# A change to a kernel

A Trainium2 kernel in raw Bass. Each change is traced through the code before it is run; then its result is given, and at the end why.

## The inputs

From the reference program:

~~~python
kernel_name = 'mk_seq_postln_d1_jaxref_r4_95e708'
~~~

The reference program's inputs, by name, type and shape:

~~~text
L0_attn_x: float32 [8, 512, 256]
L0_attn_Wq: float32 [256, 256]
L0_attn_bq: float32 [256]
L0_attn_Wk: float32 [256, 256]
L0_attn_bk: float32 [256]
L0_attn_Wv: float32 [256, 256]
L0_attn_bv: float32 [256]
L0_attn_Wo: float32 [256, 256]
L0_attn_bo: float32 [256]
L0_attn_head_mask: float32 [16]
L0_ffn_wq: float32 [256, 256]
L0_ffn_wk: float32 [256, 256]
L0_ffn_wv: float32 [256, 256]
L0_ffn_wo: float32 [256, 256]
L0_ffn_w_router: float32 [256, 8]
L0_ffn_wg: float32 [8, 256, 704]
L0_ffn_wu: float32 [8, 256, 704]
L0_ffn_wd: float32 [8, 704, 256]
L0_ffn_g1: float32 [256]
L0_ffn_g2: float32 [256]
~~~

## The kernel

This version passes the check below. Parts that the changes do not touch are left out, as marked.

~~~python
from contextlib import ExitStack, contextmanager
import numpy as np
import concourse.bass as bass
from concourse import mybir
ALU = mybir.AluOpType
ACT = mybir.ActivationFunctionType
AX = mybir.AxisListType
F32 = mybir.dt.float32
F16 = mybir.dt.float16
BF16 = mybir.dt.bfloat16
I32 = mybir.dt.int32
ds = bass.ds
P = 128
B, S, D = 8, 512, 256
H, DH = 16, 16
T = B * S
QT = S // P
NT = T // P
KD = D // P
G, HG = 4, 4
E, F = 8, 704
FT = (F + P - 1) // P
FR = F - (FT - 1) * P
SLOT = 256
MT = 2 * T // SLOT + E - 1
SPARE = MT * SLOT
HI = SPARE // P
WP = E * D * F // P // B
LN_EPS, RMS_EPS = 1e-5, 1e-6
NEG = -1.0e30
class Tensors:
    pass
@contextmanager
def stage_semaphores(nc, prefix):
    handles = []
    def sem(name):
        handles.append(nc.alloc_semaphore(name=prefix + name))
        return handles[-1]
    yield sem
    nc.clear_and_free_semaphores(handles)
    nc.all_engine_barrier()
def setup(nc, t, w_in, router_in, first_in, row_in, vec_in):
    with ExitStack() as ctx:
        sem = ctx.enter_context(stage_semaphores(nc, ""))
        w32 = ctx.enter_context(nc.sbuf_tensor("w32", [P, 8, KD, D], F32))
        r32 = ctx.enter_context(nc.sbuf_tensor("r32", [P, KD, E], F32))
        scale = ctx.enter_context(nc.sbuf_tensor("w_scale", [P, 8, KD], F32))
        bv_wide = ctx.enter_context(nc.sbuf_tensor("bv_wide", [P, 2, KD, P], F16))
        ps_bias = ctx.enter_context(nc.psum_tensor("ps_bias", [P, D], F32))
        loaded, filled, scaled, split_hi, split_lo = map(sem, (
            "setup_loaded", "setup_filled", "weight_scale_ready", "weights_hi", "weights_lo"))
        w_loaded = [sem(f"weight_loaded{j}") for j in range(9)]
        others_loaded, bias_mm = sem("others_loaded"), sem("bias_mm")
        bv_hi, bv_lo, bias_out = sem("bv_hi"), sem("bv_lo"), sem("bias_out")
        block = ctx.enter_context(nc.Block())
        mask_loaded, mask_scaled = sem("mask_loaded"), sem("mask_scaled")
        def by_dim(x, o):
            return x[:, o * P // 2:(o + 1) * P // 2].rearrange("p (d i) -> p d i", i=4)
        def by_head(x, o):
            return x.rearrange("p (i o d) -> p o d i", o=2, d=DH)[:, o]
        @block.sync
        def _(sync):
            for dst, src in first_in:
                sync.dma_start(dst, src, allow_slow_non_contiguous=True).then_inc(loaded, 16)
            for j, w in enumerate(w_in):
                if j == 3:
                    for dst, src in row_in:
                        sync.dma_start(dst, src, allow_slow_non_contiguous=True).then_inc(mask_loaded, 16)
                sync.dma_start(w32[:, j], w.rearrange("(k p) n -> p k n", p=P)).then_inc(w_loaded[j], 16)
            sync.dma_start(r32[:], router_in.rearrange("(k p) n -> p k n", p=P)).then_inc(w_loaded[8], 16)
            for dst, src in vec_in:
                sync.dma_start(dst, src, allow_slow_non_contiguous=True).then_inc(others_loaded, 16)
            sync.wait_ge(others_loaded, 16 * len(vec_in))
            sync.wait_ge(bias_out, 3)
        @block.gpsimd
        def _(pool):
            pool.memset(t.ident32[:], 0.0).then_inc(filled, 1)
            pool.memset(t.mask_qk[:], 0.0).then_inc(filled, 1)
            pool.memset(t.mask_kq[:], 0.0).then_inc(filled, 1)
            pool.wait_ge(filled, 3)
# ... lines 81 to 93 stand in the diff
            pe.wait_ge(split_lo, 8)
            pe.wait_ge(bv_hi, KD)
            pe.wait_ge(bv_lo, KD)
            n = 0
            for wh, bh in ((0, 0), (1, 0), (0, 1)):
                for k in range(KD):
                    mm = pe.matmul(ps_bias[:], bv_wide[:, bh, k], t.w_proj[:, 3, wh, k], start=n == 0, stop=n == 5)
                    n += 1
            mm.then_inc(bias_mm, 1)
        @block.vector
        def _(vector):
            vector.memset(scale[:], 1.0).then_inc(scaled, 1)
            vector.wait_ge(scaled, 1)
            vector.memset(scale[:, 0], DH ** -0.5).then_inc(scaled, 1)
            vector.wait_ge(loaded, 16 * len(first_in))
            vector.tensor_scalar(scale[:, 4], t.g1[:], DH ** -0.5, None, ALU.mult).then_inc(scaled, 1)
            for j in (5, 6):
                vector.tensor_copy(scale[:, j], t.g1[:]).then_inc(scaled, 1)
            vector.tensor_scalar(t.bq[:], t.bq[:], DH ** -0.5, None, ALU.mult).then_inc(scaled, 1)
            vector.wait_ge(scaled, 6)
            vector.wait_ge(mask_loaded, 16 * len(row_in))
            vector.tensor_copy(scale[:, 3], t.head_mask[:]).then_inc(mask_scaled, 1)
            for k in range(KD):
                wide = t.bv[:, k:k + 1].broadcast_to([P, P])
                vector.tensor_copy(bv_wide[:, 0, k], wide).then_inc(bv_hi, 1)
                vector.wait_ge(bv_hi, k + 1)
                vector.tensor_tensor(bv_wide[:, 1, k], wide, bv_wide[:, 0, k], ALU.subtract).then_inc(bv_lo, 1)
            vector.wait_ge(mask_scaled, 1)
            for j in range(8):
                for k in range(KD):
                    n = j * KD + k + 1
                    vector.wait_ge(split_hi, n)
                    if j in (0, 1, 4, 5):
                        for c, o in ((0, 0), (0, 1), (1, 0), (1, 1)):
                            part = slice(c * P, (c + 1) * P)
                            low = vector.scalar_tensor_tensor(
                                by_dim(t.w_proj[:, j, 1, k, part], o), by_head(w32[:, j, k, part], o),
                                scale[:, j, k:k + 1], by_dim(t.w_proj[:, j, 0, k, part], o), ALU.mult, ALU.subtract)
                        low.then_inc(split_lo, 1)
                    else:
                        vector.scalar_tensor_tensor(t.w_proj[:, j, 1, k], w32[:, j, k], scale[:, j, k:k + 1],
                                                    t.w_proj[:, j, 0, k], ALU.mult, ALU.subtract).then_inc(split_lo, 1)
            for k in range(KD):
                vector.wait_ge(split_hi, 8 * KD + k + 1)
                vector.tensor_tensor(t.w_router[:, 1, k], r32[:, k], t.w_router[:, 0, k],
                                     ALU.subtract).then_inc(split_lo, 1)
            vector.wait_ge(split_lo, 9 * KD)
            vector.wait_ge(bias_mm, 1)
            vector.wait_ge(others_loaded, 16 * len(vec_in))
            vector.tensor_tensor(t.bo[:], ps_bias[:], t.bo[:], ALU.add).then_inc(bias_out, 1)
            for first in (0, P // 2):
                low_dims = slice(first, first + P // 4)
                vector.tensor_scalar(t.sin[low_dims], t.sin[low_dims], -1.0, None, ALU.mult).then_inc(bias_out, 1)
        @block.scalar
        def _(act):
            act.wait_ge(scaled, 6)
            for j in range(8):
                act.wait_ge(w_loaded[j], 16)
                if j == 3:
                    act.wait_ge(mask_scaled, 1)
                for k in range(KD):
                    if j in (0, 1, 4, 5):
                        for c, o in ((0, 0), (0, 1), (1, 0), (1, 1)):
                            part = slice(c * P, (c + 1) * P)
                            high = act.activation(by_dim(t.w_proj[:, j, 0, k, part], o),
                                                  by_head(w32[:, j, k, part], o), ACT.Copy, scale=scale[:, j, k:k + 1])
                        high.then_inc(split_hi, 1)
                    else:
                        act.activation(t.w_proj[:, j, 0, k], w32[:, j, k], ACT.Copy,
                                       scale=scale[:, j, k:k + 1]).then_inc(split_hi, 1)
            act.wait_ge(w_loaded[8], 16)
            for k in range(KD):
                act.activation(t.w_router[:, 0, k], r32[:, k], ACT.Copy).then_inc(split_hi, 1)
            act.wait_ge(split_hi, 9 * KD)
def attention_tensors(nc, ctx, t):
    sb = lambda n, s, d: ctx.enter_context(nc.sbuf_tensor(n, s, d))
    t.ident_bf = sb("ident_bf", [P, P], BF16)
    t.mask_qk, t.mask_kq = sb("mask_qk", [P, HG, P], BF16), sb("mask_kq", [P, HG, P], BF16)
    t.cos, t.sin = sb("rope_cos", [P, S], F32), sb("rope_sin", [P, S], F32)
    t.w_proj = sb("w_proj", [P, 8, 2, KD, D], F16)
# ... lines 174 to 177 left out
def attention_layers(nc, t, xT_dram, x_dram, x1_dram, matrices):
# ... lines 179 to 187 left out
    at = lambda u, kt: 0 if kt % 2 == 0 else width(u, kt - 1)
# ... lines 189 to 214 left out
    with ExitStack() as ctx:
# ... lines 216 to 218 left out
        ps = lambda n, s, d: ctx.enter_context(nc.psum_tensor("a_" + n, s, d))
# ... lines 220 to 231 left out
        probs = sb("probs", [P, 2, HG, 2 * S], F32)
# ... lines 233 to 249 left out
        ps_s, ps_m = ps("ps_s", [P, 3, S], F32), ps("ps_m", [P, 3, S], F32)
# ... lines 251 to 254 left out
        swapped, cos_out, sin_out, rope_out, qk_hi, qk_lo = map(sem, (
            "swapped", "cos_out", "sin_out", "rope_out", "qk_hi", "qk_lo"))
# ... lines 257 to 266 left out
        part_stored, squared, x_summed, n_out, filled, power_set = map(sem, (
            "part_stored", "squared", "x_summed", "n_out", "filled", "power_set"))
# ... lines 269 to 272 left out
        def score_items(u, quarter):
            if not causal(u):
                return [("whole", 2 * (quarter % 2) + i % 2, 2 * (quarter // 2) + i // 2) for i in range(4)]
            return ((("first", 0, 0), ("first", 1, 0), ("diagonal", 1, 0), ("first", 2, 0)),
                    (("first", 3, 0), ("second", 0, 1), ("diagonal", 0, 0), ("second", 1, 1)),
# ... lines 278 to 281 left out
        def _(sync):
# ... lines 283 to 294 left out
            def swap(h):
                if half(h) and causal(h // 2):
# ... lines 297 to 301 left out
                    for d, s in ((0, m), (m, 0), (2 * m, 3 * m), (3 * m, 2 * m)):
                        sync.dma_start(q_swap[d:d + m], q32[s:s + m, h % 2]).then_inc(swapped, 16)
# ... lines 304 to 308 left out
            def load_qk(h):
                if not half(h):
                    return
                if h == 0:
                    sync.wait_ge(filled, 1)
# ... lines 314 to 316 left out
                for o in range(2):
                    src = qk_dram[h].rearrange("f (o d i) s -> o d f (i s)", o=2, i=4)[o]
                    for n, (q_part, k_part) in enumerate(((0, 3), (0, 2), (1, 2))):
                        first = o * P // 2 + n * DH
                        sync.dma_start(qkx[first:first + DH, :, h % 4].rearrange("p w i s -> p w (i s)"),
                                       src[:, q_part:k_part + 1:k_part - q_part]).then_inc(qk_loaded[h % 4], 16)
            def load_rows(h):
                if half(h):
                    emptied_piece(sync, "rows", h // 2, h % 2)
                    for o in range(2):
                        first = o * P // 2 + 3 * DH
                        sync.dma_start(qkx[first:first + 1, 0, h % 4], rows[4 * o:4 * o + 4, h % 2]
# ... lines 329 to 426 left out
        def _(pool):
# ... lines 428 to 435 left out
            def turn_half(h):
                if half(h) and causal(h // 2):
                    k = h - NH // 2
                    pool.wait_ge(swapped, 64 * (k + 1))
# ... lines 440 to 522 left out
            for i, value in enumerate((-0.5, LN_EPS, RMS_EPS, -1.0)):
# ... lines 524 to 551 left out
        def _(pe):
# ... lines 553 to 582 left out
            def turn_x(u, hl):
                pe.wait_ge(x_loaded, 16 * (u + 1))
                for k in range(KD):
                    for q in range(QT):
                        first = hl * D + k * P
                        mm = pe.transpose(ps_x16[:, k * S + q * P:k * S + (q + 1) * P],
                                          x_parts[:, q, first:first + P], t.ident16[:])
# ... lines 590 to 631 left out
                if piece is None:
                    return
                kind, u, k = piece
                if numbers[piece] > 0:
                    pe.wait_ge(piece_out, numbers[piece])
                if kind == "qk":
                    project(u, k)
                elif kind == "v":
                    project_v(u, k)
                elif kind == "turn":
                    turn_x(u, k)
                elif kind == "rows":
                    turn_maxima(u, k)
                elif kind == "out":
                    project_out(u, k)
                elif kind == "parts":
                    turn_parts(u, k)
                else:
                    route(u)
            def where(n, j):
                o, i = j % 2, 2 * (n % 2) + j // 2
                first = o * P // 2
                return first, (n // 2) % 4, i
            def free_score(n, number):
                h = n // 2
                if number == items(n):
                    pe.wait_ge(rows_loaded[h % 4], 32 * (h // 4 + 1))
                if number >= 3:
                    pe.wait_ge(exp_out, number - 2)
            def free_maximum(n, number):
                h = n // 2
                if number == items(n):
                    pe.wait_ge(qk_loaded[h % 4], 96 * (h // 4 + 1))
                if number >= 3:
                    pe.wait_ge(max_out, number - 2)
            def product(out, n, j, kt, q0, start=True, stop=True, q1=S):
                first, r, pair = where(n, j)
                return pe.matmul(out, kx[first:first + 49, r, pair, kt * P:(kt + 1) * P],
                                 qx[first:first + 49, r, pair, q0:q1], start=start, stop=stop)
            def dot(out, n, j, q, k0, k1, start=True, stop=True):
                first, r, pair = where(n, j)
                return pe.matmul(out, qx[first:first + 48, r, pair, q * P:(q + 1) * P],
                                 kx[first:first + 48, r, pair, k0:k1], start=start, stop=stop)
            def score(n, quarter, i):
                u = n // G
                if not group(n) or i >= len(score_items(u, quarter)):
                    return
                kind, j, k = score_items(u, quarter)[i]
                if kind == "diagonal":
                    return
                number = items(n) + scores_before(u, quarter) + i
                bank = number % 3
                free_score(n, number)
                if kind == "whole":
                    mm = product(ps_s[:, bank], n, j, k, 0)
                elif kind == "first":
                    mm = product(ps_s[:, bank, 0:3 * P], n, j, 0, P)
                else:
                    w = S - (k + 1) * P
                    for a in range(2):
                        mm = product(ps_s[:, bank, a * w:(a + 1) * w], n, 2 * a + j, k, (k + 1) * P)
                mm.then_inc(scores_mm, 1)
            def maximum(n, quarter, i):
                if group(n) and plain(n // G):
                    number = items(n) + 4 * quarter + i
                    free_maximum(n, number)
                    dot(ps_m[:, number % 3], n, (1, 0, 3, 2)[i], quarter, 0, S).then_inc(max_mm, 1)
            def causal_maximum(n, quarter, i):
                if not (group(n) and causal(n // G)):
                    return
                number = items(n) + 3 * quarter + i
                free_maximum(n, number)
                bank, o = number % 3, (1, 0, 0, 1)[quarter]
                if i == 0:
                    q = 2 - quarter // 2
                    for a in range(2):
                        mm = dot(ps_m[:, bank, a * q * P:(a + 1) * q * P], n, 2 * a + o, q, 0, q * P)
                else:
                    mm = dot(ps_m[:, bank, 0:3 * P], n, 2 * (quarter // 2) + o, 3, 0, 3 * P)
                mm.then_inc(max_mm, 1)
# ... lines 712 to 730 stand in the diff
                        kt = 2 * k + a // 2
                        scored = product(ps_s[:, s_bank, part], n, 2 * (a % 2) + o, kt, kt * P,
                                         start=False, stop=a == 3, q1=(kt + 1) * P)
                    if maximum_here:
                        q, j = 2 * (quarter // 2) + a // 2, 2 * (a % 2) + m_half
                        found = dot(ps_m[:, m_bank, part], ahead, j, q, q * P, (q + 1) * P, start=False, stop=a == 3)
                if score_here:
                    scored.then_inc(scores_mm, 1)
                if maximum_here:
                    found.then_inc(max_mm, 1)
            def weigh(n, kt):
                if not group(n):
                    return
                u, g = n // G, n % G
                pe.wait_ge(exp_out, items(n) + 8 if kt < 2 else items(n + 1))
                if kt == 0:
                    emptied_piece(pe, "v", u, 1)
                    if n > 0:
                        pe.wait_ge(o_out, n)
                w, first = width(u, kt), at(u, kt)
                for j in range(HG):
                    mm = pe.matmul(ps_o[32 * j:32 * (j + 1), S - w:S], v_one[:, u % 2, kt, g * HG + j, :],
                                   probs[:, kt // 2, j, first:first + w], start=kt == 0, stop=kt == QT - 1)
                mm.then_inc(pv_mm, 1)
            for n in range(FIRST, LAST):
                for quarter in range(4):
                    for i in range(2):
                        score(n, quarter, i)
                        maximum(n + 3, quarter, i)
                        if i == 0:
                            causal_maximum(n + 3, quarter, 0)
                    a_piece(n, quarter)
                    diagonals(n, n + 3, quarter)
                    for i in range(2, 4):
                        score(n, quarter, i)
                        maximum(n + 3, quarter, i)
                        if i == 3:
                            causal_maximum(n + 3, quarter, 2)
                    if quarter < 2:
                        weigh(n - 1, 2 + quarter)
                    else:
                        weigh(n, quarter - 2)
        @block.scalar
        def _(act):
            def move_qk(u, c):
                h, w = 2 * u + c // 2, c % 2
                filled_piece(act, "qk", u, c)
                if h >= 2:
                    act.wait_ge(qk_lo, h - 1)
                if causal(u):
                    act.activation(q32[:, h % 2, w], ps_x[:], ACT.Copy).then_inc(piece_out, 1)
                else:
                    bias = (t.bk if w else t.bq)[:, c // 2:c // 2 + 1]
                    act.activation(q32[:, h % 2, w], ps_x[:], ACT.Identity, bias=bias).then_inc(piece_out, 1)
            def move_v(u, i):
                filled_piece(act, "v", u, i)
                if u >= 2:
                    act.wait_ge(pv_mm, 16 * (u - 1))
                else:
                    act.wait_ge(filled, 2)
                act.activation(v_one[:, u % 2, 2 * i:2 * i + 2, :, 0:DH],
                               ps_x[:].rearrange("p (k h d) -> p k h d", k=2, d=DH), ACT.Copy).then_inc(piece_out, 1)
            def move_rows(u, c):
                h = 2 * u + c
                filled_piece(act, "rows", u, c)
                if h >= 2:
                    act.wait_ge(rows_loaded[(h - 2) % 4], 32 * ((h - 2) // 4 + 1))
                act.activation(rows[:, h % 2], ps_x16[0:8, 0:S], ACT.Copy).then_inc(piece_out, 1)
            def move_x(u):
                filled_piece(act, "turn", u, 0)
                filled_piece(act, "v", u - 2, 1)
                act.activation(xT[:, u % 2, 0].rearrange("p k s -> p (k s)"), ps_x16[:], ACT.Copy).then_inc(piece_out, 1)
            def move_parts(u):
                filled_piece(act, "parts", u, 0)
                if causal(u - 1):
                    filled_piece(act, "logits", u - 1, 0)
                act.activation(nT[:, 0].rearrange("p k s -> p (k s)"), ps_x16[:], ACT.Copy).then_inc(piece_out, 1)
            def empty_piece(n, i):
                piece = piece_at(n, i)
                if piece is None:
# ... lines 811 to 822 left out
            def exponential(n, quarter, i):
# ... lines 824 to 834 left out
                src = ps_s[:, number % 3]
                if kind == "whole":
                    dst = probs[:, k // 2, j, (k % 2) * S:(k % 2 + 1) * S]
                elif kind == "first":
                    src, dst = src[:, 0:3 * P], probs[:, 0, j, P:S]
                elif kind == "diagonal":
                    gap = at(u, 2 * k + 1)
                    dst = probs[:, k, j:HG:2, 0:2 * gap].rearrange("p j (k q) -> p k j q", k=2)[:, :, :, 0:P]
                    src = src.rearrange("p (k j q) -> p k j q", k=2, j=2)
                else:
                    w, first = S - (k + 1) * P, at(u, k) + P
                    src = src[:, 0:2 * w].rearrange("p (j q) -> p j q", j=2)
                    dst = probs[:, k // 2, j:HG:2, first:first + w]
# ... lines 848 to 906 left out
        def _(vector):
# ... lines 908 to 913 left out
            def row_max(n, quarter, i):
                if group(n) and plain(n // G):
# ... lines 916 to 920 left out
                    take(n, number, shift_max[:, (n // 2) % 2, quarter, j % 2, pair:pair + 1], ps_m[:, number % 3])
            def causal_row_max(n, quarter, i):
# ... lines 923 to 927 left out
                if i == 0:
                    q = 2 - quarter // 2
                    take(n, number, neg_off[:, s, q, o, pair:pair + 2],
                         ps_m[:, bank, 0:2 * q * P].rearrange("p (j k) -> p j k", j=2))
                elif i == 1:
                    q = 2 * (quarter // 2)
                    take(n, number, neg_max[:, s, q:q + 2, 1 - o, pair:pair + 2],
                         ps_m[:, bank].rearrange("p (q j k) -> p q j k", q=2, j=2))
                else:
                    pair += quarter // 2
                    take(n, number, neg_off[:, s, 3, o, pair:pair + 1], ps_m[:, bank, 0:3 * P])
# ... lines 939 to 1025 left out
            vector.memset(kx, 1.0).then_inc(filled, 1)
            vector.memset(v_one[:], 1.0).then_inc(filled, 1)
            vector.memset(neg_off[:], -NEG).then_inc(filled, 1)
            vector.wait_ge(filled, 3)
# ... lines 1030 to 1075 left out
def load_experts(sync, t, experts):
    for e in experts:
# ... lines 1078 to 1085 left out
        for hl in range(2):
            down = t.w_dram[2][hl][e]
            sync.dma_start(t.w_down[:, e, hl, 0:FT - 1],
                           down[0:(FT - 1) * P].rearrange("(k p) n -> p k n", p=P)).then_inc(t.down_loaded, 16)
            sync.dma_start(t.w_down[0:FR, e, hl, FT - 1], down[(FT - 1) * P:F]).then_inc(t.down_loaded, 16)
def route_tokens(nc, t):
    with ExitStack() as ctx:
        sem = ctx.enter_context(stage_semaphores(nc, "r_"))
        sb = lambda n, s, d: ctx.enter_context(nc.sbuf_tensor("r_" + n, s, d))
        ps = lambda n, s, d: ctx.enter_context(nc.psum_tensor("r_" + n, s, d))
# ... lines 1096 to 1101 left out
        both = sb("both", [P, NT, E], F32)
        gap, e_gap, one_more = sb("gap", [P, NT], F32), sb("e_gap", [P, NT], F32), sb("one_more", [P, NT], F32)
        earlier, ones = sb("earlier", [P, P], F32), sb("ones", [P, P], F32)
# ... lines 1105 to 1109 left out
        before, row = sb("before", [P, E, NT], F32), sb("row", [P, NT, E], F32)
# ... lines 1111 to 1136 left out
        def _(pool):
            iota = lambda out, pattern, base, mult: pool.iota(
                out, pattern, base=base, channel_multiplier=mult,
# ... lines 1140 to 1150 left out
            pool.affine_select(out=earlier[:], in_=ones[:], pattern=[[1, P]], compare_op=ALU.is_gt, fill=0.0,
                               base=0, channel_multiplier=-1).then_inc(made, 1)
# ... lines 1153 to 1168 left out
        def _(pe):
# ... lines 1170 to 1176 left out
            for v, values in enumerate((by_tile, by_row)):
# ... lines 1178 to 1186 left out
        def _(vector):
# ... lines 1188 to 1196 left out
            for c in range(2):
# ... lines 1198 to 1202 left out
                if c == 0:
                    chained(vector.scalar_tensor_tensor(flat(left[:]), flat(chosen[:, 0]), NEG, flat(source[:]),
# ... lines 1205 to 1225 left out
            chained(vector.tensor_tensor(row[:], ps_c[:, 0].rearrange("p (k e) -> p k e", e=E),
                                         before[:].rearrange("p e k -> p k e"), ALU.add))
            for c in range(2):
                chained(vector.tensor_tensor(mine[:], row[:], chosen[:, c], ALU.mult))
# ... lines 1230 to 1254 left out
def expert_tiles(nc, t):
    with ExitStack() as ctx:
# ... lines 1257 to 1259 left out
        ps = lambda n, s, d: ctx.enter_context(nc.psum_tensor("e_" + n, s, d))
# ... lines 1261 to 1328 left out
        def _(pe):
# ... lines 1330 to 1355 left out
            def down(r, s):
# ... lines 1357 to 1373 left out
            def tile(r, s, before, following):
# ... lines 1375 to 1379 left out
                if before is not None:
                    down(*before)
# ... lines 1382 to 1393 left out
            down(LAST + 1, 0)
# ... lines 1395 to 1425 left out
        def _(vector):
# ... lines 1427 to 1430 left out
            def tile(r, s, before):
                for i in range(FG):
                    c = s * FG + i
                    bank, turns = c % 2, r * FG + c // 2
                    parts = [(P, slice(0, 2))] if i < FG - 1 else [(P, slice(0, 1)), (FR, slice(1, 2))]
# ... lines 1436 to 1442 left out
                    for rows, m in parts:
                        f = slice(2 * i + m.start, 2 * i + m.stop)
# ... lines 1445 to 1457 left out
def combine(nc, t, out):
    with ExitStack() as ctx:
# ... lines 1460 to 1469 left out
        first, summed, stat_out, aggregated, power, mid_out, rstd_out, shift_out, done = map(sem, (
            "first", "summed", "stat_out", "aggregated", "power", "mid_out", "rstd_out", "shift_out", "done"))
# ... lines 1472 to 1488 left out
        def _(pool):
            for i, value in enumerate((-0.5, LN_EPS, -1.0)):
# ... lines 1491 to 1504 left out
        def _(vector):
            def weigh(b, s, k):
                vector.wait_ge(loaded[s], k * 32 + 32)
                vector.wait_ge(done, before_last(b) * QT)
                for c, ready in enumerate((first, summed)):
                    for q in range(QT):
                        w = t.weight[:, :, ds(b * QT + q, 1)]
                        if c == 1:
                            vector.wait_ge(first, b * QT + (q + 1))
# ... lines 1514 to 1536 left out
def feed_forward_kernel(nc, a, out):
    with ExitStack() as top:
# ... lines 1539 to 1544 left out
        t.w_dram = [[dram(f"w_{name}_{hl}", [E, *shape], F16) for hl in ("hi", "lo")]
                    for name, shape in (("gate", (D, F)), ("up", (D, F)), ("down", (F, D)))]
# ... lines 1547 to 1550 left out
        with ExitStack() as ctx:
            attention_tensors(nc, ctx, t)
            row = lambda x: x.rearrange("(o n) -> o n", o=1).broadcast_to([P, x.shape[0]])
            head_columns = lambda dst, src: [
                (dst[o * P // 2:(o + 1) * P // 2], src.rearrange("(i o d) k -> o d i k", o=2, d=DH)[o]) for o in range(2)]
            setup(nc, t, [a["A_W" + k] for k in "qkvo"] + [a["F_w" + k] for k in "qkvo"], a["w_router"],
# ... lines 1557 to 1561 left out
                  [*head_columns(t.bk, a["bk"]), (t.g2[:, 0], row(a["g2"])), (t.bo[:], row(a["bo"])),
                   *[(x[first:first + P // 2], a[n][0:DH].rearrange("e (o s) -> e o s", o=1).broadcast_to([DH, 4, S]))
                     for x, n in ((t.cos, "cos"), (t.sin, "sin")) for first in (0, P // 2)]])
# ... lines 1565 to 1602 left out
~~~

## The check

Each version is built for the chip and then run in the instruction-level simulator with its race detector on. The run must end, and the outputs must be finite and agree with the reference within bounds. A version can fail by a data race, a semaphore race, a deadlock, NaN or inf, wrong values, a read of memory that it has not written, or a refusal by the build. The simulator fills memory that was never written with NaN and refuses most reads of bytes that still belong to an earlier tile.

## Change 1, to the kernel above

~~~diff
--- before.py
+++ after.py
@@ -81,13 +81,18 @@
             pool.affine_select(out=t.ident32[:], in_=t.ident32[:], pattern=[[-1, P]], compare_op=ALU.not_equal,
                                fill=1.0, base=0, channel_multiplier=1).then_inc(filled, 1)
             for i in range(HG):
-                for x, along, down in ((t.mask_qk, -1, 1), (t.mask_kq, 1, -1)):
-                    pool.affine_select(out=x[:, i], in_=x[:, i], pattern=[[along, P]], compare_op=ALU.is_ge,
-                                       fill=NEG, base=0, channel_multiplier=down).then_inc(filled, 1)
-            pool.wait_ge(filled, 12)
+                pool.affine_select(out=t.mask_kq[:, i], in_=t.mask_kq[:, i], pattern=[[1, P]], compare_op=ALU.is_ge,
+                                   fill=NEG, base=0, channel_multiplier=-1).then_inc(filled, 1)
+            for j, (first, row) in enumerate(((0, P // 2), (P // 2, 0))):
+                pool.wait_ge(filled, 8 + HG * j)
+                for i in range(HG):
+                    x = t.mask_qk[first:first + P // 2, i]
+                    pool.affine_select(out=x, in_=x, pattern=[[-1, P]], compare_op=ALU.is_ge,
+                                       fill=NEG, base=row, channel_multiplier=1).then_inc(filled, 1)
+            pool.wait_ge(filled, 16)
             pool.tensor_copy(t.ident16[:], t.ident32[:]).then_inc(filled, 1)
             pool.tensor_copy(t.ident_bf[:], t.ident32[:]).then_inc(filled, 1)
-            pool.wait_ge(filled, 14)
+            pool.wait_ge(filled, 18)
         @block.tensor
         def _(pe):
             pe.wait_ge(split_hi, 8)
@@ -712,19 +717,24 @@
             def diagonals(n, ahead, quarter):
                 score_here = group(n) and causal(n // G)
                 maximum_here = group(ahead) and causal(ahead // G)
-                mask = lambda x: x.rearrange("p i q -> p (i q)")
+                halves = (slice(0, P // 2), slice(P // 2, P))
+                def masked(out, mask, swapped):
+                    for c in range(2):
+                        r = halves[c ^ swapped]
+                        pe.matmul(out[halves[c]], t.ident_bf[r, r], mask[r].rearrange("p i q -> p (i q)"),
+                                  start=True, stop=False)
                 if score_here:
                     i = 2 if quarter < 2 else 1
                     kind, o, k = score_items(n // G, quarter)[i]
                     number = items(n) + scores_before(n // G, quarter) + i
                     s_bank = number % 3
                     free_score(n, number)
-                    pe.matmul(ps_s[:, s_bank], t.ident_bf[:], mask(t.mask_kq[:]), start=True, stop=False)
+                    masked(ps_s[:, s_bank], t.mask_kq[:], 0)
                 if maximum_here:
                     number = items(ahead) + 3 * quarter + 1
                     m_bank, m_half = number % 3, (0, 1, 1, 0)[quarter]
                     free_maximum(ahead, number)
-                    pe.matmul(ps_m[:, m_bank], t.ident_bf[:], mask(t.mask_qk[:]), start=True, stop=False)
+                    masked(ps_m[:, m_bank], t.mask_qk[:], 1)
                 for a in range(4):
                     part = slice(a * P, (a + 1) * P)
                     if score_here:
~~~

### Trace

1. The diff, hunk by hunk.
- Hunk 1 (setup, GpSimd): `mask_kq` gets its own loop with unchanged arguments. `mask_qk` is built in two 64-partition halves with `base=row`, (first, row) = (0, 64) and (64, 0), behind a new `pool.wait_ge(filled, 8 + HG * j)`. The final waits on `filled` go from 12 to 16 and from 14 to 18.
- Hunk 2 (`diagonals`, TensorE): each full mask matmul becomes two matmuls, K = 64, M = 64, N = 512, writing partition halves of `ps_s[:, s_bank]` or `ps_m[:, m_bank]`. `swapped` is 0 for `ps_s` and 1 for `ps_m`. It reads `t.ident_bf`, `t.mask_kq` and `t.mask_qk`.

2. The count on `filled`. Three memsets give 3, and `pool.wait_ge(filled, 3)` follows. The identity select gives 4. Four `mask_kq` selects give 8. For j = 0 the wait is for 8, which needs every increment issued so far. Four selects give 12. For j = 1 the wait is 8 + 4 = 12, again the full count. Four more give 16, matching `wait_ge(filled, 16)`. Two copies give 18. The old code had 4 + 8 = 12 and 14, so the same arithmetic reproduces its constants. No wait can be met by a different set of increments, and none is unreachable.

3. GpSimd neighbours. The Trainium skill, "GPSIMD Engine Reference", warns that consecutive Pool instructions are no barrier between cores. Each in-place select reads bytes written by a memset, and `wait_ge(filled, 3)` closes that. The eight `mask_qk` selects touch disjoint (half, i) regions. The copies read `ident32`, written at count 4, behind the wait for 16. The selects start at partitions 0 and 64 and cover 64 partitions in SBUF, bf16 on both sides. Every byte of `mask_qk` is still written, first by the memset.

4. Contents of `mask_qk`. The old predicate was p − x ≥ 0: keep 0 where key column x ≤ query row p, else `NEG`. Question: does the channel index count from the start of the slice or from partition 0? The Trainium skill does not say.
- First half, first = 0, base 64: both readings give 64 + p − x, so partitions 0–63 hold logical rows 64–127.
- Second half, first = 64, base 0: with a slice-relative index c, partition 64 + c holds c − x, logical rows 0–63. With an absolute index it holds rows 64–127 again.
The relative reading gives a mask with its halves exchanged, which is what `swapped = 1` expects. Under the absolute reading query rows 0–63 would see 64 further keys in the row maximum. That maximum is subtracted as a shift through row 48 of `product`, the scores are still masked by `mask_kq`, and `v_one` carries the ones for the denominator. The shift would largely cancel. This point does not decide the forecast.

5. Values of `masked` for `ps_s`, `swapped` = 0.
- c = 0: r = 0:64. `out[0:64] = ident[0:64, 0:64].T @ mask_kq[0:64]`, logical rows 0–63.
- c = 1: r = 64:128. `out[64:128] = ident[64:128, 64:128].T @ mask_kq[64:128]`, rows 64–127.
Both identity blocks are 64×64 identities. `lhsT` and `rhs` share a start partition. N = 4·128 = 512 fp32, exactly one 2 KiB bank. The result equals the old single matmul.

6. Values for `ps_m`, `swapped` = 1.
- c = 0: r = 64:128. `out[0:64]` receives partitions 64–127 of `mask_qk`, logical rows 0–63 under the relative reading.
- c = 1: r = 0:64. `out[64:128]` receives partitions 0–63, logical rows 64–127.
This also reproduces the old mask. The parameter `swapped` shadows the semaphore of that name only inside `masked`, and `c ^ swapped` works on the integers 0 and 1.

7. Written-bits with two `start=True` in one bank. Question: does the second clear what the first set? The Trainium skill, "PSUM — Partial Sum Buffer", states that a first matmul clears bits over the bank only on the quadrants it writes. c = 0 covers quadrants 0 and 1, and c = 1 covers quadrants 2 and 3. Each clears its own quadrants and sets all 512 columns there. The later `product(... start=False)` and `dot(... start=False)` write 128 partitions × 128 columns and find the bits set, so they add. This suspicion is closed.

8. Row tiles and banks among TensorE neighbours. The same page quotes the rule that different column tiles may share a bank, but different row tiles may not access one bank at the same time, and software has to synchronise them. Its measured error is for the same bank and quadrant. The Trainium skill, "TensorE: Matmul & The Clock Gate", takes the row tile from the operands' start partition, and says matmuls in different row groups run concurrently even though they start and end in program order. The sequence in one `diagonals` call with both flags set:
- M1: rows 0–63, `ps_s` bank, partitions 0–63.
- M2: rows 64–127, same bank, partitions 64–127.
- waits in `free_maximum` on `qk_loaded` and `max_out`.
- M3: rows 64–127, `ps_m` bank, partitions 0–63.
- M4: rows 0–63, same bank, partitions 64–127.
- a = 0: `product` into `ps_s`, then `dot` into `ps_m`, each on all 128 partitions.
M1/M2 and M3/M4 are different row tiles in one bank with no wait between them, though on disjoint quadrants.

9. The overlap with the accumulating matmuls. `where` gives `first = (j % 2) * 64`. In `product` j = `2 * (a % 2) + o`, so the rows are o·64 to o·64 + 48. From `score_items`, quarter 0 has ("diagonal", 1, 0), o = 1, and quarter 1 has ("diagonal", 0, 0), o = 0. In `dot` the rows start at `m_half`·64, with `m_half` = 0, 1, 1, 0.
- Quarter 0, `dot`: rows 0–47. M3 used rows 64–127 and wrote partitions 0–63, columns 0–511, of the same bank. The `dot` at a = 0 adds into partitions 0–127, columns 0–127. That is a different row tile on the same bytes.
- Quarter 1, `dot`: rows 64–111. M4, on rows 0–63, wrote partitions 64–127 of those columns.
- Quarter 0, `product`: rows 64–112 against M1 on rows 0–63, sharing partitions 0–63.
- Quarter 1, `product`: rows 0–48 against M2 on rows 64–127, sharing partitions 64–127.
Either parity conflicts with one of the two halves. The old mask matmul occupied all 128 rows, so it shared rows with every later `product` and `dot` and could not overlap them in the array.

10. Is there an ordering line? None of M1–M4 carries `then_inc`. The waits of `free_maximum` concern DMA loads and VectorE reads. The first causal trip has `ahead` = n + 3 causal while n is not, so `score_here` is false. The sequence is then M3, M4, `dot`, with no instruction between. With `m_half` = 0 at quarter 0, M3 (rows 64–127), M4 (rows 0–63) and the `dot` (rows 0–47) all target one bank. The `dot` shares rows with M4 but not with M3, whose quadrants 0 and 1 it writes. At quarter 1 the `dot` follows M4 directly on disjoint rows and the same quadrants 2 and 3. The bodies of `causal` and `group` are left out, and a causal group must exist for `diagonals` to act at all.

11. Weighing. Semaphore counts, initialisation, operand legality, written-bits and values close in steps 2 to 7, with the channel-index question of step 4 at most a late and mild effect. The fault in steps 9 and 10 lies in the instruction stream itself and is there on every schedule: TensorE writes from disjoint row tiles into the same bank and quadrants, with nothing ordering them. It is met at the first causal `diagonals` call, before any output is compared. The forecast is a PSUM bank conflict reported as a data race.

Verdict before the run: it fails with a data race (chance of passing: 14 in 100).

### Result

The version passed the check. It also gave the right result on a Trainium2 chip.

## Why change 1 passed

A near version failed with a data race:

~~~text
RaceCondition: Serialization hazard (Pool instruction with Q7 core 4 reading SBUF partitions 64-79 then Pool instruction with Q7 core 0 reading SBUF partitions 64-79): the earlier instruction is Pool instruction #10 and engine Pool is only synchronized with Pool instructions through #7 when the current instruction issues; two Q7 cores both reading, or both writing, the same 16 SBUF partitions at the same time can corrupt data and hang the Pool engine (seen on trn2 hardware). Make the Pool engine wait for the earlier instruction's completion before it issues the current one.
Earlier instruction:
[cut]
~~~

From that version to this one:

~~~diff
--- before.py
+++ after.py
@@ -84,5 +84,7 @@
                 pool.affine_select(out=t.mask_kq[:, i], in_=t.mask_kq[:, i], pattern=[[1, P]], compare_op=ALU.is_ge,
                                    fill=NEG, base=0, channel_multiplier=-1).then_inc(filled, 1)
-                for first, row in ((0, P // 2), (P // 2, 0)):
+            for j, (first, row) in enumerate(((0, P // 2), (P // 2, 0))):
+                pool.wait_ge(filled, 8 + HG * j)
+                for i in range(HG):
                     x = t.mask_qk[first:first + P // 2, i]
                     pool.affine_select(out=x, in_=x, pattern=[[-1, P]], compare_op=ALU.is_ge,
~~~

The exposed place was the select on `t.mask_qk[first:first + P // 2, i]` with `first` = 64. The deciding rule comes from the near version's message: two Q7 cores must not both read, or both write, the same 16 SBUF partitions at once. On trn2 this has been seen to corrupt data and hang the engine, as the message says; the near version was not run on a chip.

Core 4 reading partitions 64-79 fits a 128-partition select, and core 0 reading them fits the slice that starts at 64.

The near version interleaved the half selects with the `mask_kq` selects, with no wait between `pool.wait_ge(filled, 3)` and `pool.wait_ge(filled, 16)`. The message says Pool was synchronized through #7, likely the last memset. The earlier instruction, #10, is likely the select on `t.mask_kq[:, i]` for i = 0, and the later one the first upper-half select.

`pool.wait_ge(filled, 8 + HG * j)` closes this. The count 8 is 3 memsets, 1 identity select and 4 `mask_kq` selects, so every full-width select has finished before any half select. The wait for 12 precedes the upper half. `pool.wait_ge(filled, 16)` keeps the full-width copies behind it. A version with only one of the two loop waits was not run. The original `setup` had only 128-partition selects, so there each partition stayed with one core.

The trace in hindsight. Step 8 is true but incomplete where it says "Its measured error is for the same bank and quadrant." The PSUM page reports that error for different row tiles of one tiling mode, and the step dropped the qualifier. Step 8 is wrong to list a wait on `qk_loaded`: in `diagonals`, `number` is `items(ahead) + 3 * quarter + 1`, never `items(ahead)`, so `free_maximum` can reach only its `max_out` wait there. Steps 9 to 11 then assumed that disjoint rows alone mean overlapping writes.

The printed shapes differ. `masked` issues 64-row, 64-column matmuls, while `product` and `dot` use 49 or 48 rows by 128 columns, likely another tiling mode. Within one `diagonals` call, same-shape pairs in one bank are M1/M2 and M3/M4 on disjoint quadrants, or `product` and `dot` calls whose rows stay fixed by `o` or `m_half`. Step 11's fault "on every schedule" is false: the passing version has this sequence, the detector reported nothing, and the chip result was right.

Step 3 checked bytes only and never asked which core serves the slice at 64. Step 2's counts are right but never asked what the new wait protects.

To carry over. When a change mixes GpSimd instructions on a slice starting at partition 64 with 128-partition ones, check for a completion wait between them even if the tensors differ. Before calling two TensorE writes a row-tile conflict, compare their tile shapes as well as their rows, banks and quadrants.
